# A change to a kernel

A Trainium2 kernel in raw Bass for eight cores. Each change is traced through the code before it is run; then its result is given, and at the end why.

## The inputs

The reference program's inputs, by name, type and shape, before any split over the cores:

~~~text
x: float32 [2, 512, 128]
cond_1024: float32 [2, 128]
L0_cond_w_q: float32 [128, 128]
L0_cond_b_q: float32 [128]
L0_cond_w_k: float32 [128, 128]
L0_cond_b_k: float32 [128]
L0_cond_w_v: float32 [128, 128]
L0_cond_b_v: float32 [128]
L0_cond_w_o: float32 [128, 128]
L0_cond_b_o: float32 [128]
L0_cond_w_f1: float32 [128, 512]
L0_cond_b_f1: float32 [512]
L0_cond_w_f2: float32 [512, 128]
L0_cond_b_f2: float32 [128]
L0_cond_w_ada: float32 [128, 768]
L0_cond_b_ada: float32 [768]
L0_ffn_wqkv: float32 [2, 128, 1536]
L0_ffn_q_scale: float32 [2, 64]
L0_ffn_k_scale: float32 [2, 64]
L0_ffn_wo: float32 [2, 512, 128]
L0_ffn_ln_g: float32 [2, 128]
L0_ffn_ln_b: float32 [2, 128]
L0_ffn_w1: float32 [2, 128, 682]
L0_ffn_b1: float32 [2, 682]
L0_ffn_w2: float32 [2, 341, 128]
L0_ffn_b2: float32 [2, 128]
~~~

## The kernel

This version passes the check below. Parts that the changes do not touch are left out, as marked.

~~~python
import math
from contextlib import ExitStack
import concourse.bass as bass
from concourse import mybir
F32 = mybir.dt.float32
F16 = mybir.dt.float16
BF16 = mybir.dt.bfloat16
I32 = mybir.dt.int32
ALU = mybir.AluOpType
ACT = mybir.ActivationFunctionType
AXX = mybir.AxisListType.X
P = 128
CORES_PER_BATCH = 4
WARM = 14
WIN = 64
QK_SCALE = 8.0
HALO = 2 * (WIN + 2)
EPS = 1e-7
MAX_TANH = 0.99998998641967773438
MAX_ARTANH = 0.5 * math.log((1 + MAX_TANH) / (1 - MAX_TANH))
EXP_SCALE_BITS = 12
RSQRT_MAGIC = 0x5F1A3FF9
RSQRT_A1, RSQRT_B1 = -3.1810379028320312, 2.9611756801605225
RSQRT_A2, RSQRT_B2 = -0.677375078201294, 0.9602981805801392
SMALL_NORM = 1 / 32
SMALL_RATIO = math.atanh(SMALL_NORM) / SMALL_NORM
# ... lines 27 to 45 left out
def adaln_ffn_kernel(nc, x, ada_pack, eye_pack, pre_pack, post_pack, local_pack, layer_pack, out):
    S, D = x.shape
    T = S // P
    TQ = LOCAL_TILES
# ... lines 50 to 62 left out
    with ExitStack() as ctx:
        def sb(name, shape, dt=F32):
            return ctx.enter_context(nc.sbuf_tensor(name, shape, dt))
        bank = ctx.enter_context(nc.psum_tensor("bank", [P, 8, 512], F32))
        def bk(i, n=512, at=0):
            return bank[:, i, at:at + n]
# ... lines 69 to 89 left out
        pick = parts["pick"].rearrange("p (a n) -> p a n", a=2)
        masks = parts["masks"]
        shift = parts["shift"].rearrange("p (k m) -> p k m", k=3)
        wqkv = [parts["wqkv", l] for l in range(DEPTH)]
        wqk_half = [parts["wqk_half", l] for l in range(DEPTH)]
        wo = [parts["wo", l].rearrange("p (c n) -> p c n", n=D) for l in range(DEPTH)]
        w1 = [parts["w1", l] for l in range(DEPTH)]
        w2 = [parts["w2", l].rearrange("p (c n) -> p c n", n=D) for l in range(DEPTH)]
        b1 = [parts["b1", l].rearrange("p (k c) -> p k c", k=2) for l in range(DEPTH)]
        ln = [parts["ln", l] for l in range(DEPTH)]
        b2 = [parts["b2", l] for l in range(DEPTH)]
# ... lines 101 to 106 stand in the diff
        def carve(at, pattern, dt=F32, **sizes):
            n = math.prod(sizes.values()) // (4 // mybir.dt.size(dt))
            a = room[:, at[0]:at[0] + n]
            at[0] += n
            return (a if dt == F32 else a.bitcast(dt)).rearrange(f"p ({pattern}) -> p {pattern}", **sizes)
        in_attention, in_layers = [0], [0]
        x_in = sb("x_in", [P, T, D])
        cond_rep = sb("cond_rep", [P, P])
        ada_col = sb("ada_col", [P, 2])
        ada_row = sb("ada_row", [P, 4, D])
        bn6 = sb("bn6", [P, T, 12])
        mean_var = sb("mean_var", [P, T, 2])
        sml = sb("sml", [P, 32, T])
# ... lines 120 to 159 left out
        qk_inv = sb("qk_inv", [P, 2 * WIN])
        q_inv = sb("q_inv", [P, NW * PAIRS])
        v_loc = sb("v_loc", [P, NW, LH, LD + 1])
        q_loc = sb("q_loc", [P, PAIRS, QN])
        k_loc = sb("k_loc", [P, PAIRS, SQ])
        less_max = sb("less_max", [P, NW, PAIRS])
        less_logit = sb("less_logit", [P, NW, PAIRS])
        p_loc = sb("p_loc", [P, NW, PAIRS, P])
        pT_loc = sb("pT_loc", [P, NW, PAIRS, P])
        o_den = sb("o_den", [P, NW, PAIRS])
        o_loc = sb("o_loc", [P, NW, PAIRS, LD])
# ... lines 171 to 177 stand in the diff
        ls_mm lmax_s lp_s lpT_mm lpT_act lpT_dve lpv_mm lo_s loT_mm loT_s lwo_mm lx1_s lsh_mm lhn_s lhT_mm lhT_act lhT_dve lg_mm la_mm lgate_s lff_s lf2_mm""".split()
        q = {n: ctx.enter_context(nc.semaphore(n)) for n in names}
        ADA, ROW, XT, NORMS = 7, 0, (6, 1), 7
        QKV = (2, 3, 4, 5)
        IDLE = 5
        KT, QT = (0, 2, 4, 5), (6, 7)
        TURN, HEADS_T = 6, 5
        WO, H2T, Z, ZN, Z2 = 7, 4, (0, 1, 2, 3), (6, 7), (4, 5)
        of_tile = [range(4 * t, 4 * t + 4) for t in range(TQ)]
        each = lambda i: [of_tile[t][i] for t in range(TQ)]
# ... lines 188 to 196 left out
        def twice(a):
            return a.rearrange("p t h d -> p (t h) d").unsqueeze(2).to_broadcast([P, a.shape[1] * H, 2, HD])
# ... lines 199 to 211 left out
            for t in range(TQ):
                sp.wait_ge(q["x_s"], DEPTH * TQ + t + 1)
                sp.dma_start(out[t * P:(t + 1) * P, :], x_layer[:, DEPTH, t, :]).then_inc(q["out_s"], 16)
            sp.wait_ge(q["out_s"], 16 * TQ)
        @block.gpsimd
        def _(pool):
            pool_v = nc.gpsimd
            pool_v.memset(q_pad[:, :, :, :].rearrange("p g j t -> p (g j t)").bitcast(I32), 0).then_inc(q["zero_s"], 1)
            pool_v.memset(v_aug[:, :, :, :], 0.0).then_inc(q["zero_s"], 1)
            pool.wait_ge(q["zero_s"], 2)
# ... lines 222 to 232 stand in the diff
                to = u_kv[:, t, :, :, :].rearrange("p i h d -> p (i h d)")
                pool_v.tensor_tensor(to, to, b_kvq[:, 0:2 * D], ALU.add).then_inc(q["u_pool"], 1)
            pool.wait_ge(q["zero_s"], 3)
            pool.wait_ge(q["head_s"], 1)
            kv_f = factor[:, 0:2 * T * H].rearrange("p (t i h) -> p t i h", t=T, i=2)
            for t in range(T):
                pool_v.tensor_tensor(v_aug[:, t, :, 0:HD], u_kv[:, t, 1, :, :],
                                     kv_f[:, t, 1, :].unsqueeze(2).to_broadcast([P, H, HD]), ALU.mult).then_inc(q["v_s"], 1)
            pool.wait_ge(q["high_s"], 3)
            ks = four(k_split[:, T // 2:])
            pool_v.tensor_tensor(ks[:, :, 1:4:2, :], twice(k_f[:, T // 2:]), ks[:, :, 0:3:2, :], ALU.subtract).then_inc(q["late_split_s"], 1)
            pool.wait_ge(q["local_in"], 16)
            for l in range(DEPTH):
                for x in range(2):
# ... lines 247 to 252 stand in the diff
                    pool_v.tensor_tensor(k_rot[:, r, :], k_terms[:, r, 0, :], k_terms[:, r, 1, :], ALU.add).then_inc(q["lkrot_s"], 1)
                for r in range(PAIRS):
                    pool.wait_ge(q["lqterms_s"], l * PAIRS + r + 1)
                    pool_v.tensor_tensor(q_loc[:, r, :], q_terms[:, r, 0, :], q_terms[:, r, 1, :], ALU.add).then_inc(q["lqrot_s"], 1)
                for t in range(TQ):
                    half = slice(WIN, P) if t == 0 else slice(0, WIN)
# ... lines 259 to 264 stand in the diff
            def stay_awake(spare, n):
                for _ in range(n):
                    mm(bk(spare), warm[:, :], warm[:, :].unsqueeze(1).to_broadcast([P, 4, P]), start=True, stop=True)
            pe.wait_ge(q["warm_s"], 1)
            stay_awake(QKV[0], WARM)
            pe.wait_ge(q["ada_in"], 16)
            for k in range(2):
                last = mm(bank[:, ADA, k:k + 1], w_ada[:, k * D:(k + 1) * D], parts["cond"], start=True, stop=True)
            last.then_inc(q["ada_mm"], 1)
            pe.wait_ge(q["cond_rep_s"], 1)
            mm(bk(ROW), cond_rep[:, :], w_ada[:, 2 * D:6 * D], start=True, stop=True).then_inc(q["ada_mm"], 1)
            stay_awake(QKV[0], 6)
            pe.wait_ge(q["eye_in"], 16)
            for t in range(T):
                pe.wait_ge(q["xn_s"], t + 1)
                tr(bank[:, XT[t // 2], t % 2 * P:(t % 2 + 1) * P], xn[:, t, :], eye_f).then_inc(q["xT_mm"], 1)
            pe.wait_ge(q["pre_in"], 16)
            def project_in(t):
                pe.wait_ge(q["hT_s"], t // 2 + 1)
                n = 3 * D if t < TQ else 2 * D
                mm(bk(QKV[t], n), hT[:, t * P:(t + 1) * P], w_kvq[:, 0:n], start=True, stop=True).then_inc(q["qkv_mm"], 1)
            project_in(0)
            for i, half in enumerate((1, 0)):
                pe.wait_ge(q["hsq_s"], i + 1)
                for t in range(half * T // 2, (half + 1) * T // 2):
                    last = mm(bank[:, NORMS, 16 + t:17 + t], hT_sq[:, t * P:(t + 1) * P], ones_col[:, :], start=True, stop=True)
            last.then_inc(q["hn_mm"], 1)
            for t in range(1, T):
                project_in(t)
            for step, n in ((1, 6), (TQ, 21)):
                pe.wait_ge(q["u_s"], step)
                stay_awake(XT[0], n)
            pe.wait_ge(q["head_s"], 1)
            stay_awake(XT[0], 10)
            pe.wait_ge(q["eyes"], 1)
            for split, to, n, done in ((q_split, QT, TQ, "qT_mm"), (k_split, KT, T, "kT_mm")):
                for t in range(n):
                    if t < T // 2:
                        pe.wait_ge(q["split_s"], 1 if split is q_split else 2)
                    else:
                        pe.wait_ge(q["late_split_s"], 1)
                    for g in range(G):
                        last = tr(bank[:, to[t], :].bitcast(F16)[:, g * P:(g + 1) * P],
                                  split[:, t, 4 * g:4 * g + 4, :, :].rearrange("p a b c -> p (a b c)"), eye_h[:, :])
                    last.then_inc(q[done], 1)
                stay_awake(XT[1], 2 if split is q_split else 4)
            def scores(n):
# ... lines 312 to 321 left out
                for hp in range(2):
                    two = slice(64 * hp, 64 * hp + 64)
                    last = mm(bk(2 * (n % 2) + hp, 2 * width), k_T[two, g, kt * P:(kt + 1) * P],
                              q_pad[two, g, 2 * hp:2 * hp + 2, first:first + width], start=True, stop=True)
                last.then_inc(q["scores_mm"], 1)
            def weigh(n):
# ... lines 328 to 330 left out
                if n == 0:
                    pe.wait_ge(q["v_s"], T)
                if kt == 0 and u >= 2:
                    pe.wait_ge(q["oraw_s"], u - 1)
                for j in range(4):
                    last = mm(bank[32 * j:32 * j + 32, 4 + u % 2, 0:width], v_aug[:, kt, 4 * g + j, :],
# ... lines 337 to 368 left out
            pe.wait_ge(q["tanh_in"], 1)
            stay_awake(IDLE, 24)
            pe.wait_ge(q["ln_num"], 2)
            stay_awake(IDLE, 24)
            for t in range(TQ):
                pe.wait_ge(q["h2_s"], t + 1)
                last = tr(bank[:, H2T, t * P:(t + 1) * P], xn[:, t, :], eye_f)
# ... lines 376 to 384 left out
            def z_norm(c):
                pe.wait_ge(q["zsq_s"], c + 1)
                for t in range(TQ):
                    last = mm(bk(ZN[t], 1), z_sq[:, c, t * P:(t + 1) * P], ones_col[:, :], start=(c == 0), stop=(c == FC - 1))
# ... lines 389 to 398 left out
            pe.wait_ge(q["tanh_in"], 2)
# ... lines 400 to 408 left out
            def keys(l, r):
# ... lines 410 to 413 left out
                for i, w in enumerate((wqkv, wqk_half)):
                    last = mm(bk(L_K[r], SQ, i * SQ), w[l][:, INNER + r * P:INNER + (r + 1) * P], hs_T[:, :], start=True, stop=True)
                last.then_inc(q["lk_mm"], 1)
            def queries(l, r):
                for i, w in enumerate((wqkv, wqk_half)):
# ... lines 419 to 423 left out
            def key_norms(l):
                pe.wait_ge(q["lkterms_s"], l * PAIRS + L_K.index(L_KN) + 1)
                for r in range(PAIRS):
                    pe.wait_ge(q["lksq_s"], l * PAIRS + r + 1)
                    for c in range(SQ // WIN):
                        last = mm(bank[32 * c:32 * c + 32, L_KN, 0:WIN], gather[:, r, :], k_sq[:, r, c * WIN:(c + 1) * WIN],
                                  start=(r == 0), stop=(r == PAIRS - 1), skip_group_check=True)
                last.then_inc(q["lkn_mm"], 1)
            def query_norms(l):
                for r in range(PAIRS):
                    pe.wait_ge(q["lqsq_s"], l * PAIRS + r + 1)
                    for c in range(P // 32):
                        at = min(c, NW - 1) * WIN
                        last = mm(bank[32 * c:32 * c + 32, L_KN, WIN:2 * WIN], gather[:, r, :], q_sq[:, r, at:at + WIN],
# ... lines 438 to 447 left out
            def query_scales(l):
                pe.wait_ge(q["lkterms_s"], l * PAIRS + L_K.index(L_QI) + 1)
                for a in range(2):
                    last = mm(bank[WIN * a:WIN * a + WIN, L_QI, 0:NW * PAIRS], qk_inv[:, WIN:2 * WIN], pick[:, a, :],
                              start=True, stop=True, skip_group_check=True)
                last.then_inc(q["lpick_mm"], 1)
            def window_mask(l, j):
# ... lines 455 to 458 left out
                mm(bk(W_S[j]), eye_b[:, :], mask_b[:, j, :].unsqueeze(1).to_broadcast([P, PAIRS, P]), start=True, stop=False)
            def window_scores(l, j):
                pe.wait_ge(q["lqrot_s"], (l + 1) * PAIRS)
                pe.wait_ge(q["lkeys_s"], l * SQ // WIN + j + 2)
                for r in range(PAIRS):
                    for a in range(2):
                        head = slice(WIN * a, WIN * a + WIN)
                        last = mm(bank[head, W_S[j], r * P:(r + 1) * P], q_loc[head, r, j * WIN:(j + 1) * WIN],
                                  k_loc[head, r, j * WIN:j * WIN + P], start=False, stop=(r == PAIRS - 1))
                last.then_inc(q["ls_mm"], 1)
            def window_transpose(l, j):
                for r in range(PAIRS):
                    pe.wait_ge(q["lp_s"], (l * NW + j) * PAIRS + r + 1)
                    last = tr(bank[:, W_PT[j], r * P:(r + 1) * P], p_loc[:, j, r, :], eye_f)
                last.then_inc(q["lpT_mm"], 1)
            def window_values(l, j):
# ... lines 475 to 482 left out
                for r in range(PAIRS):
                    for a in range(2):
                        last = mm(bank[WIN * a:WIN * a + WIN, W_PV[j], r * (LD + 1):(r + 1) * (LD + 1)],
# ... lines 486 to 488 left out
            def window_out(l, j):
                pe.wait_ge(q["lo_s"], l * NW + j + 1)
                for r in range(2):
                    last = tr(bank[:, W_OT[j], r * P:(r + 1) * P],
# ... lines 493 to 510 left out
            def up(l, t, to, at, done):
                pe.wait_ge(q[("lhT_act", "lhT_dve")[t]], l + 1)
                for c, (c0, cn) in enumerate(HC):
                    last = mm(bank[0:cn, to[t], c * P:(c + 1) * P], w1[l][:, at + c0:at + c0 + cn], hT[:, t * P:(t + 1) * P], start=True, stop=True)
                last.then_inc(q[done], 1)
            def down(l, t):
                for c, (c0, cn) in enumerate(HC):
# ... lines 518 to 564 left out
        def _(act):
            ac = nc.scalar.activation
            def logs(step, n):
                act.wait_ge(q["ln_num"], step)
                ac(sml[:, 2, 0:n], sml[:, 0, 0:n], ACT.Ln, bias=ones_col[:, 0:1], scale=1.0)
                ac(sml[:, 3, 0:n], sml[:, 0, 0:n], ACT.Ln, bias=ones_col[:, 0:1], scale=-1.0).then_inc(q["ln_den"], 1)
            def tanh(step):
                act.wait_ge(q["tanh_in"], step)
                ac(sml[:, 9, 0:TQ], sml[:, 8, 0:TQ], ACT.Tanh).then_inc(q["tanh_s"], 1)
            nc.scalar.preload_act_table(ACT.Ln)
            logs(1, T)
            act.wait_ge(q["ada_s"], 1)
            act.wait_ge(q["xT_mm"], T)
            for half in (1, 0):
                if half == 0:
                    act.wait_ge(q["hT_s"], 1)
                ac(hT_sq[:, half * S // 2:(half + 1) * S // 2], bk(XT[half], S // 2), ACT.Square,
                   scale=ada_col[:, 1:2], bias=ada_col[:, 0:1]).then_inc(q["hsq_s"], 1)
            act.wait_ge(q["cut_s"], 1)
            for t in range(TQ, T):
                act.wait_ge(q["qkv_mm"], t + 1)
                ac(u_kv[:, t, :, :, :].rearrange("p i h d -> p (i h d)"), bk(QKV[t], 2 * D), ACT.Copy, scale=sml[:, 7, t:t + 1]).then_inc(q["ucut_s"], 1)
            for t in range(T):
                if t < TQ:
                    act.wait_ge(q["u_s"], t + 1)
                else:
                    act.wait_ge(q["u_pool"], t - TQ + 1)
                if t < TQ:
                    ac(u_sq[:, t, 2 * D:], u_q[:, t, :, :].rearrange("p h d -> p (h d)"), ACT.Square)
                ac(u_sq[:, t, 0:2 * D], u_kv[:, t, :, :, :].rearrange("p i h d -> p (i h d)"), ACT.Square).then_inc(q["usq_s"], 1)
            nc.scalar.preload_act_table(ACT.Exp)
            act.wait_ge(q["kq_f_s"], 1)
            ac(four(q_split)[:, :, 0:2, :], twice(q_f), ACT.Copy).then_inc(q["high_s"], 1)
            for half in range(T // 2):
                ts_ = slice(2 * half, 2 * half + 2)
                act.wait_ge(q["kq_f_s"], 2 + half)
                ac(four(k_split[:, ts_])[:, :, 0:3:2, :], twice(k_f[:, ts_]), ACT.Copy).then_inc(q["high_s"], 1)
# ... lines 602 to 609 left out
            for n in range(NS):
# ... lines 611 to 614 left out
                ac(probs[:, n % 3, :, 0:width], bank[:, 2 * (n % 2):2 * (n % 2) + 2, 0:width], ACT.Exp,
                   scale=2.0 ** (-2 * EXP_SCALE_BITS) / math.sqrt(HD)).then_inc(q["probs_s"], 1)
            act.wait_ge(q["gated_s"], TQ)
            for t in range(TQ):
                last = ac(junk_act[:, t, :], bank[:, WO, t * P:(t + 1) * P], ACT.Square, accum_out=sml[:, 10, t:t + 1])
# ... lines 620 to 628 left out
            for t in range(TQ):
                last = ac(junk_act[:, 2 + t, :], a_sb[:, t, :], ACT.Square, accum_out=sml[:, 10, t:t + 1])
# ... lines 631 to 662 left out
            def gate(l, t):
                act.wait_ge(q["lg_mm"], l * TQ + t + 1)
                for c, (c0, cn) in enumerate(HC):
                    ac(gate_T[0:cn, c, t * P:(t + 1) * P], bank[0:cn, F_GATE[t], c * P:(c + 1) * P], ACT.Gelu,
# ... lines 667 to 690 left out
        def _(dve):
            v = nc.vector
            chain = [0]
            def mark(ins):
                chain[0] += 1
                ins.then_inc(q["dve_step"], 1)
                return chain[0]
            def after(step):
                dve.wait_ge(q["dve_step"], step)
            def link(ins):
                after(mark(ins))
            def tt(o, a, b, op):
                link(v.tensor_tensor(o, a, b, op))
            def ts(o, a, s1, op0, s2=None, op1=ALU.bypass):
                link(v.tensor_scalar(o, a, s1, s2, op0, op1))
            def stt(o, a, sc, b, op0, op1):
                link(v.scalar_tensor_tensor(o, a, sc, b, op0, op1))
            def rsqrt_parts(y, a, meanwhile=()):
                n = math.prod(a.shape[1:])
                like = a.shape[1:]
                f, u, w = (root[:, i, 0:n] if len(like) == 1 else root[:, i, 0:n].rearrange("p (k t) -> p k t", k=like[0]) for i in range(3))
                ts(y.bitcast(I32), a.bitcast(I32), -0.5, ALU.mult, float(RSQRT_MAGIC), ALU.add)
                if n == TQ:
                    for t in range(TQ):
                        last = v.scalar_tensor_tensor(f[:, t:t + 1], y[:, t:t + 1], y[:, t:t + 1], a[:, t:t + 1], ALU.mult, ALU.mult)
                    link(last)
                else:
                    tt(f, y, y, ALU.mult)
                    tt(f, f, a, ALU.mult)
                for step in meanwhile:
                    step()
                v.scalar_tensor_tensor(u, f, RSQRT_A1, f, ALU.add, ALU.mult)
                stt(w, f, RSQRT_A2, f, ALU.add, ALU.mult)
                return u, w
            def rsqrt(y, a, meanwhile=()):
# ... lines 726 to 748 stand in the diff
                    if written:
                        after(written[t])
                    steps.append(mark(v.bn_stats(bn6[:, t, 0:6], src[:, t, :])))
                for t in range(n):
                    after(steps[t])
                    steps[t] = mark(v.bn_aggr(mean_var[:, t, :], bn6[:, t, 0:6]))
                return steps
            def inverse_std(n, step, moments_at, meanwhile=None):
                r = lambda k: sml[:, k, 0:n]
                K = 2 * SMALL_RATIO
                for t in range(n):
                    after(moments_at[t])
# ... lines 761 to 772 stand in the diff
                stt(r(6), r(6), 1e-6, r(6), ALU.mult, ALU.mult)
                if meanwhile:
                    meanwhile()
                dve.wait_ge(q["ln_den"], step)
                tt(r(5), r(2), r(3), ALU.subtract)
# ... lines 778 to 785 stand in the diff
            moments_at = moments(x_in, T)
            def adaln_columns():
                dve.wait_ge(q["ada_mm"], 1)
                tt(ada_col[:, :], bk(ADA, 2), parts["b_ada"][:, 0:2], ALU.add)
                v.tensor_scalar(ada_col[:, 1:2], ada_col[:, 1:2], 1.0, None, ALU.add).then_inc(q["ada_s"], 1)
            inverse_std(T, 1, moments_at)
            for t in range(T):
                v.tensor_scalar(xn[:, t, :], x_in[:, t, :], mean_var[:, t, 0:1], sml[:, 4, t:t + 1], ALU.subtract, ALU.mult).then_inc(q["xn_s"], 1)
            adaln_columns()
            dve.wait_ge(q["ada_s"], 1)
            for half in range(2):
                dve.wait_ge(q["xT_mm"], (half + 1) * T // 2)
                if half:
                    dve.wait_ge(q["hsq_s"], 1)
                v.tensor_scalar(hT[:, half * S // 2:(half + 1) * S // 2], bk(XT[half], S // 2), ada_col[:, 1:2], ada_col[:, 0:1],
                                ALU.mult, ALU.add).then_inc(q["hT_s"], 1)
            dve.wait_ge(q["ada_mm"], 2)
            dve.wait_ge(q["pre_in"], 16)
# ... lines 804 to 811 stand in the diff
            def head_squares(t):
                dve.wait_ge(q["usq_s"], t + 1)
                last = v.tensor_reduce(kv2[:, t, :, :].rearrange("p i h -> p (i h)"), u_sq[:, t, 0:2 * D].rearrange("p (h d) -> p h d", d=HD), AXX, ALU.add)
                if t < TQ:
                    last = v.tensor_reduce(q2[:, t, :], u_sq[:, t, 2 * D:].rearrange("p (h d) -> p h d", d=HD), AXX, ALU.add)
                return last
            for t in range(TQ):
                dve.wait_ge(q["qkv_mm"], t + 1)
                f = sml[:, 7, t:t + 1]
                if t < TQ:
                    v.scalar_tensor_tensor(u_q[:, t, :, :].rearrange("p h d -> p (h d)"), bk(QKV[t], D, 2 * D), f, b_kvq[:, 2 * D:], ALU.mult, ALU.add)
                v.scalar_tensor_tensor(u_kv[:, t, :, :, :].rearrange("p i h d -> p (i h d)"), bk(QKV[t], 2 * D), f, b_kvq[:, 0:2 * D],
                                       ALU.mult, ALU.add).then_inc(q["u_s"], 1)
            for t in range(T):
                last = head_squares(t)
            link(last)
            link(v.tensor_reduce(norm2[:, n_heads:], norm2[:, 0:n_heads].rearrange("p (i h) -> p i h", h=H), AXX, ALU.add))
            ts(norm2[:, :], norm2[:, :], EPS * EPS, ALU.max)
            rsqrt(factor[:, :], norm2[:, :])
            ts(factor[:, n_heads:], factor[:, n_heads:], RATIO * MAX_ARTANH, ALU.mult, RATIO, ALU.min)
            hf = factor[:, 0:n_heads].rearrange("p (i h) -> p i h", h=H)
            v.scalar_tensor_tensor(hf, hf, MAX_ARTANH, factor[:, n_heads:].unsqueeze(2).to_broadcast([P, n_all, H]),
                                   ALU.mult, ALU.min).then_inc(q["head_s"], 1)
            dve.wait_ge(q["head_s"], 1)
            kv_f = factor[:, 0:2 * T * H].rearrange("p (t i h) -> p t i h", t=T, i=2)
            q_ff = factor[:, 2 * T * H:n_heads].rearrange("p (t h) -> p t h", t=TQ)
            v.scalar_tensor_tensor(q_f[:, :, :, :].rearrange("p t h d -> p (t h) d"), u_q[:, :, :, :].rearrange("p t h d -> p (t h) d"),
                                   2.0 ** EXP_SCALE_BITS, q_ff.rearrange("p t h -> p (t h)").unsqueeze(2).to_broadcast([P, TQ * H, HD]),
                                   ALU.mult, ALU.mult).then_inc(q["kq_f_s"], 1)
            for half in range(T // 2):
                for t in (2 * half, 2 * half + 1):
                    last = v.scalar_tensor_tensor(k_f[:, t, :, :], u_kv[:, t, 0, :, :], 2.0 ** EXP_SCALE_BITS,
                                                  kv_f[:, t, 0, :].unsqueeze(2).to_broadcast([P, H, HD]), ALU.mult, ALU.mult)
                last.then_inc(q["kq_f_s"], 1)
            dve.wait_ge(q["high_s"], 1)
            qs = four(q_split)
            v.tensor_tensor(qs[:, :, 2:4, :], twice(q_f), qs[:, :, 0:2, :], ALU.subtract).then_inc(q["split_s"], 1)
            dve.wait_ge(q["high_s"], 2)
            ks = four(k_split[:, 0:2])
            v.tensor_tensor(ks[:, :, 1:4:2, :], twice(k_f[:, 0:2]), ks[:, :, 0:3:2, :], ALU.subtract).then_inc(q["split_s"], 1)
# ... lines 852 to 869 left out
            for u, (g, first, width) in enumerate(UNITS):
# ... lines 871 to 880 left out
                link(v.reciprocal(over, results[:, :, :, HD]))
                v.tensor_tensor(o_tok[:, tiles, 4 * g:4 * g + 4, :], results[:, :, :, 0:HD],
                                over.unsqueeze(3).to_broadcast([P, width // P, 4, HD]), ALU.mult).then_inc(q["otok_s"], 1)
            heads_T(1)
            def mobius_step(a, i_gate, x_old, x_new, step, signal=None):
                r = lambda k: sml[:, k, 0:TQ]
                for t in range(TQ):
                    if step == 2:
                        dve.wait_ge(q["a_s"], t + 1)
                    v.tensor_tensor(w_sb[:, t, :], a[:, t, :], ada_row[:, i_gate, :], ALU.mult).then_inc(q["gated_s"], 1)
                for t in range(TQ):
                    dve.wait_ge(q["gated_s"], (step - 1) * TQ + t + 1)
                    for i, (k, b) in enumerate(((11, w_sb[:, t, :]), (12, x_old[:, t, :]))):
                        last = v.tensor_tensor_reduce(out=junk[:, 2 * t + i, :], in0=w_sb[:, t, :], in1=b, scale=1.0, scalar=0.0,
                                                      op0=ALU.mult, op1=ALU.add, accum_out=sml[:, k, t:t + 1])
                link(last)
# ... lines 897 to 912 stand in the diff
                v.tensor_tensor(r(11), r(9), r(9), ALU.mult)
                of_w = mark(v.tensor_tensor(r(15), r(19), r(9), ALU.mult))
                dots = [mark(v.tensor_scalar(col(16, t), col(9, t), col(12, t), 1.0, ALU.mult, ALU.add)) for t in range(TQ)]
                for t in range(TQ):
                    after(dots[t])
                    under = mark(v.scalar_tensor_tensor(col(18, t), col(11, t), col(13, t), col(16, t), ALU.mult, ALU.add))
                v.tensor_tensor(r(14), r(16), r(11), ALU.add)
                after(of_w)
                terms = [mark(v.tensor_scalar(w_sb[:, t, :], w_sb[:, t, :], col(15, t), None, ALU.mult)) for t in range(TQ)]
                after(under)
                ts(r(18), r(18), EPS, ALU.max)
                v.reciprocal(r(20), r(18))
                sums = []
                for t in range(TQ):
                    after(terms[t])
                    sums.append(mark(v.scalar_tensor_tensor(w_sb[:, t, :], x_old[:, t, :], col(14, t), w_sb[:, t, :], ALU.mult, ALU.add)))
                steps = []
                for t in range(TQ):
                    after(sums[t])
                    last = v.tensor_scalar(x_new[:, t, :], w_sb[:, t, :], col(20, t), None, ALU.mult)
                    if signal:
                        last.then_inc(q[signal], 1)
# ... lines 935 to 938 left out
            x_mid_at = mobius_step(bk(WO, SQ).rearrange("p (t d) -> p t d", d=D), 0, x_in, x_mid, 1)
            moments_at = moments(x_mid, TQ, x_mid_at)
            def centre():
                for t in range(TQ):
                    v.scalar_tensor_tensor(xn[:, t, :], x_mid[:, t, :], mean_var[:, t, 0:1], ada_row[:, 2, :], ALU.subtract, ALU.mult)
            inverse_std(TQ, 2, moments_at, centre)
            shifted = [mark(v.scalar_tensor_tensor(xn[:, t, :], xn[:, t, :], sml[:, 4, t:t + 1], ada_row[:, 1, :], ALU.mult, ALU.add))
                       for t in range(TQ)]
            for t in range(TQ):
                after(shifted[t])
# ... lines 949 to 964 stand in the diff
            mobius_step(a_sb[:, :, :], 3, x_mid, x_layer[:, 0], 2, "x_s")
            step_of = [0] * TQ
            def done(t, ins):
                step_of[t] = mark(ins)
            def ready(t):
                after(step_of[t])
            scratch = lambda t, i, n: root[:, i, WIN * t:WIN * t + n]
            def guess(t, y, a):
                ready(t)
                done(t, v.tensor_scalar(y.bitcast(I32), a.bitcast(I32), -0.5, float(RSQRT_MAGIC), ALU.mult, ALU.add))
            def quadratics(t, n):
                ready(t)
                f, u, w = (scratch(t, i, n) for i in range(3))
                v.scalar_tensor_tensor(u, f, RSQRT_A1, f, ALU.add, ALU.mult)
                done(t, v.scalar_tensor_tensor(w, f, RSQRT_A2, f, ALU.add, ALU.mult))
            def first_quadratic(t, y, n):
                ready(t)
                u = scratch(t, 1, n)
                done(t, v.scalar_tensor_tensor(u, u, RSQRT_B1, y, ALU.add, ALU.mult))
            def second_quadratic(t, y, n):
                ready(t)
                done(t, v.scalar_tensor_tensor(y, scratch(t, 2, n), RSQRT_B2, scratch(t, 1, n), ALU.add, ALU.mult))
# ... lines 987 to 997 left out
            def square_of_guess(t, y, n):
                ready(t)
                done(t, v.tensor_tensor(scratch(t, 0, n), y, y, ALU.mult))
            def miss_of_guess(t, a, n):
                ready(t)
                done(t, v.tensor_tensor(scratch(t, 0, n), scratch(t, 0, n), a, ALU.mult))
            def lengths(l):
# ... lines 1005 to 1007 left out
                done(0, v.tensor_scalar(qk_norm[:, :], bk(L_KN, n), 1e-24, None, ALU.max))
                guess(0, qk_inv[:, :], qk_norm[:, :])
                square_of_guess(0, qk_inv[:, :], n)
                miss_of_guess(0, qk_norm[:, :], n)
                quadratics(0, n)
                first_quadratic(0, qk_inv[:, :], n)
                ready(0)
                v.scalar_tensor_tensor(qk_inv[:, :], scratch(0, 2, n), RSQRT_B2, scratch(0, 1, n), ALU.add, ALU.mult).then_inc(q["lqkinv_s"], 1)
# ... lines 1016 to 1024 left out
            def window_max(l, j):
                dve.wait_ge(q["ls_mm"], l * NW + j + 1)
                S4 = bk(W_S[j]).rearrange("p (r c) -> p r c", r=PAIRS)
                link(v.tensor_reduce(less_max[:, j, :], S4, AXX, ALU.max, negate=True))
# ... lines 1029 to 1033 left out
            def window_normalise(l, j):
                dve.wait_ge(q["lpv_mm"], l * NW + j + 1)
                O4 = bk(W_PV[j], PAIRS * (LD + 1)).rearrange("p (r d) -> p r d", r=PAIRS)
                link(v.reciprocal(o_den[:, j, :], O4[:, :, LD]))
                v.tensor_tensor(o_loc[:, j, :, :], O4[:, :, 0:LD], o_den[:, j, :].unsqueeze(2).to_broadcast([P, PAIRS, LD]),
                                ALU.mult).then_inc(q["lo_s"], 1)
            col = lambda k, t: sml[:, k, t:t + 1]
            def add_attention(l, t):
                dve.wait_ge(q["lwo_mm"], l * TQ + t + 1)
                v.tensor_tensor(x_between[:, l, t, :], x_layer[:, l, t, :], bk(W_WO[t], P, 3 * P), ALU.add).then_inc(q["lx1_s"], 1)
            def early_features(l, t):
                dve.wait_ge(q["lx1_s"], l * TQ + t + 1)
                v.bn_stats(bn6[:, t, 0:6], x_between[:, l, t, 0:64])
                v.tensor_copy(xn[:, t, 0:64], x_between[:, l, t, 0:64])
            def late_features(l, t):
                dve.wait_ge(q["lsh_mm"], l * TQ + t + 1)
                done(t, v.bn_stats(bn6[:, t, 6:12], bk(F_UP[t], 64)))
            def moments_of(t):
                ready(t)
                done(t, v.bn_aggr(mean_var[:, t, :], bn6[:, t, :]))
# ... lines 1054 to 1065 stand in the diff
                done(t, v.tensor_tensor(to, x_between[:, l, t, :], b2[l], ALU.add))
                if l == DEPTH - 1:
                    ready(t)
                    done(t, v.tensor_tensor(to, to, x_in[:, t, :], ALU.add))
            def gated(l, t):
                dve.wait_ge(q["la_mm"], l * TQ + t + 1)
                for c, (c0, cn) in enumerate(HC):
                    dve.wait_ge(q["lgate_s"], (l * TQ + t) * NH + c + 1)
                    to = gate_T[0:cn, c, t * P:(t + 1) * P]
                    v.scalar_tensor_tensor(to, bank[0:cn, F_HID[t], c * P:(c + 1) * P], b1[l][0:cn, 0, c:c + 1], to,
                                           ALU.add, ALU.mult).then_inc(q["lff_s"], 1)
            def add_feed_forward(l, t):
                ready(t)
                to = x_layer[:, l + 1, t, :]
# ... lines 1080 to 1086 stand in the diff
                    key_terms(l, r)
                for r in range(PAIRS):
                    query_terms(l, r)
                lengths(l)
                for c in range(SQ // WIN):
                    unit_keys(l, c)
                query_scales(l)
                window_max(l, 0)
                window_max(l, 1)
                window_max(l, 2)
                for j in range(2):
                    window_probs_T(l, j)
                for j in range(NW):
                    window_normalise(l, j)
                add_attention(l, 0)
                early_features(l, 0)
# ... lines 1103 to 1124 stand in the diff
                v.tensor_scalar(hT[:, P:SQ], bk(F_HT[1], P), ln[l][:, 0:1], ln[l][:, 1:2], ALU.mult, ALU.add).then_inc(q["lhT_dve"], 1)
                residual(l, 1)
                gated(l, 0)
                gated(l, 1)
                add_feed_forward(l, 0)
                add_feed_forward(l, 1)
def _constants(first, S):
    import numpy as np
    f = np.float32
    n = LOCAL_TILES * P
    half = np.arange(0, LOCAL_DIM, 2, dtype=f)
# ... lines 1136 to 1140 left out
    power = (t - S // 2) / f(WIN // 2)
    sc = (base[None, :] ** power[:, None]).astype(f)
# ... lines 1143 to 1172 left out
def kernel(**inputs):
# ... lines 1174 to 1179 left out
    B, S, D = x.shape
# ... lines 1181 to 1224 left out
    args = [nc.dram_tensor(f"in_{n}", maps[0][n].shape, _mybir.dt.from_np(maps[0][n].dtype), kind="ExternalInput").ap()
# ... lines 1226 to 1229 left out
    out = [results[i]["out_0"][n_local - n:] for i, n in enumerate(own)]
    return np.concatenate(out).reshape(B, S, D)
~~~

## The check

Each version is built for the chip and then run in the instruction-level simulator with its race detector on. The run must end, and the outputs must be finite and agree with the reference within bounds. A version can fail by a data race, a semaphore race, a deadlock, NaN or inf, wrong values, a read of memory that it has not written, or a refusal by the build. The simulator fills memory that was never written with NaN and refuses most reads of bytes that still belong to an earlier tile.

## Change 1, to the kernel above

~~~diff
--- before.py
+++ after.py
@@ -101,6 +101,7 @@
         eye_h = sb("eye_h", [P, P], F16)
         eye_b = sb("eye_b", [P, P], BF16)
         mask_b = sb("mask_b", [P, NW, P], BF16)
+        half_powers = sb("half_powers", [P, 2])
         ones_col = sb("ones_col", [P, 1])
         warm = sb("warm", [P, P], F16)
         room = sb("room", [P, 9 * 1024])
@@ -171,7 +172,7 @@
         oT_loc = sb("oT_loc", [P, TQ, 2, 2, P])
         gate_T = sb("gate_T", [P, NH, SQ])
         names = """warm_s x_in_s ada_in eye_in pre_in post_in local_in layer_in_0 layer_in_1 out_s eyes zero_s
-        cond_rep_s ada_mm ada_s dve_step ln_num ln_den xn_s xT_mm hT_s hsq_s hn_mm cut_s ucut_s u_pool qkv_mm u_s usq_s head_s v_s kq_f_s high_s split_s late_split_s
+        cond_rep_s ada_mm ada_s dve_step ln_num ln_den xn_s xT_mm hT_s hsq_s hn_mm square_s root_s power_s lvar_s lstd_s cut_s ucut_s u_pool qkv_mm u_s usq_s head_s v_s kq_f_s high_s split_s late_split_s
         qT_mm kT_mm qT_act qT_dve kT_act kT_dve scores_mm probs_s pv_mm oraw_s oturn_mm otok_s oT_mm oT_s wo_mm asq_s gated_s tanh_in tanh_s a_s
         h2_s h2T_mm h2T_s z_mm z_s zsq_s zn_mm z2_mm x_s rope_s
         lT_mm lT_act lT_dve lk_mm lq_mm lv_mm lksq_s lqsq_s lkterms_s lqterms_s lkrot_s lqrot_s lkn_mm lqn_mm lqkinv_s lkb_mm lkeys_s lpick_mm lqinv_s lv_s lvmid_s
@@ -222,11 +223,26 @@
             pool_v.memset(v_aug[:, :, :, HD:HD + 1], RATIO).then_inc(q["zero_s"], 1)
             pool_v.memset(oT_loc[:, 0, :, :, :], 0.0).then_inc(q["zero_s"], 1)
             pool_v.memset(v_loc[:, :, :, LD:LD + 1], 1.0).then_inc(q["zero_s"], 1)
+            powers = {}
+            for i, power in enumerate((-0.5, 0.5)):
+                powers[power] = half_powers[:, i:i + 1]
+                pool_v.memset(powers[power], power).then_inc(q["power_s"], 1)
+            pool.wait_ge(q["power_s"], 2)
+            def few_roots(y, a, power):
+                like = a.shape[1:]
+                exponent = powers[power] if len(like) == 1 else powers[power].unsqueeze(2)
+                pool_v.tensor_tensor(y, a, exponent.to_broadcast([P, *like]), ALU.pow).then_inc(q["root_s"], 1)
+            pool.wait_ge(q["square_s"], 1)
+            few_roots(sml[:, 4, 0:T], sml[:, 1, 0:T], 0.5)
             pool.wait_ge(q["ada_in"], 16)
             pool_v.tensor_copy(cond_rep[:, :], parts["cond"].to_broadcast([P, P])).then_inc(q["cond_rep_s"], 1)
             pool.wait_ge(q["eye_in"], 16)
             pool_v.tensor_copy(eye_h[:, :], eye_f).then_inc(q["eyes"], 1)
             pool_v.tensor_copy(eye_b[:, :], eye_f).then_inc(q["eyes"], 1)
+            pool.wait_ge(q["square_s"], 2)
+            few_roots(sml[:, 4, 0:T], sml[:, 1, 0:T], -0.5)
+            pool.wait_ge(q["square_s"], 3)
+            few_roots(sml[:, 7, 0:T], sml[:, 6, 0:T], -0.5)
             pool.wait_ge(q["pre_in"], 16)
             for t in range(TQ, T):
                 pool.wait_ge(q["ucut_s"], t - TQ + 1)
@@ -247,6 +263,17 @@
                     for k in range(2):
                         pool_v.tensor_scalar(rope_l[l][x][:, k, :], rope[x][:, k, :], scales[:, l, 2 * x + k:2 * x + k + 1], None,
                                              ALU.mult).then_inc(q["rope_s"], 1)
+            pool.wait_ge(q["square_s"], 4)
+            few_roots(sml[:, 16:18, 0:TQ], sml[:, 14:16, 0:TQ], -0.5)
+            pool.wait_ge(q["square_s"], 5)
+            few_roots(sml[:, 4, 0:TQ], sml[:, 1, 0:TQ], 0.5)
+            pool.wait_ge(q["square_s"], 6)
+            few_roots(sml[:, 4, 0:TQ], sml[:, 1, 0:TQ], -0.5)
+            for step in (7, 8):
+                pool.wait_ge(q["square_s"], step)
+                few_roots(sml[:, 7, 0:TQ], sml[:, 6, 0:TQ], -0.5)
+            pool.wait_ge(q["square_s"], 9)
+            few_roots(sml[:, 16:18, 0:TQ], sml[:, 14:16, 0:TQ], -0.5)
             for l in range(DEPTH):
                 for r in range(PAIRS):
                     pool.wait_ge(q["lkterms_s"], l * PAIRS + r + 1)
@@ -259,6 +286,9 @@
                     pool.wait_ge(q["lqrot_s"], (l + 1) * PAIRS)
                     pool.wait_ge(q["lv_s"], l * TQ + t + 1)
                     pool_v.tensor_copy(v_loc[half, 1, :, 0:LD], v_loc[half, 2 * t, :, 0:LD]).then_inc(q["lvmid_s"], 1)
+                for t in range(TQ):
+                    pool.wait_ge(q["lvar_s"], l * TQ + t + 1)
+                    pool_v.tensor_tensor(sml[:, 5, t:t + 1], sml[:, 1, t:t + 1], powers[-0.5], ALU.pow).then_inc(q["lstd_s"], 1)
         @block.tensor
         def _(pe):
             mm, tr = nc.tensor.matmul, nc.tensor.transpose
@@ -726,23 +756,19 @@
                 u, w = rsqrt_parts(y, a, meanwhile)
                 stt(u, u, RSQRT_B1, y, ALU.add, ALU.mult)
                 stt(y, w, RSQRT_B2, u, ALU.add, ALU.mult)
-            def rsqrt_times(y, a, by, meanwhile=()):
-                u, w = rsqrt_parts(y, a, meanwhile)
-                v.scalar_tensor_tensor(u, u, RSQRT_B1, y, ALU.add, ALU.mult)
-                stt(w, w, RSQRT_B2, by, ALU.add, ALU.mult)
-                tt(y, u, w, ALU.mult)
-            def cut(y, a, signal=None):
-                u, w = rsqrt_parts(y, a)
-                v.scalar_tensor_tensor(u, u, RSQRT_B1, y, ALU.add, ALU.mult)
-                ts(w, w, RSQRT_B2, ALU.add, MAX_ARTANH, ALU.mult)
-                if a.shape[1] == TQ:
-                    for t in range(TQ):
-                        last = v.scalar_tensor_tensor(y[:, t:t + 1], u[:, t:t + 1], w[:, t:t + 1], ones_col[:, :], ALU.mult, ALU.min)
-                    link(last)
+            squares = [0]
+            def squares_out(ins):
+                squares[0] += 1
+                ins.then_inc(q["square_s"], 1)
+            def roots_in():
+                dve.wait_ge(q["root_s"], squares[0])
+            def cut(y, signal=None):
+                roots_in()
+                if signal:
+                    v.tensor_scalar(y, y, MAX_ARTANH, 1.0, ALU.mult, ALU.min).then_inc(q[signal], 1)
+                    dve.wait_ge(q[signal], 1)
                 else:
-                    tt(y, u, w, ALU.mult)
-                    v.tensor_scalar(y, y, 1.0, None, ALU.min).then_inc(q[signal], 1)
-                    dve.wait_ge(q[signal], 1)
+                    ts(y, y, MAX_ARTANH, ALU.mult, 1.0, ALU.min)
             def moments(src, n, written=None):
                 steps = []
                 for t in range(n):
@@ -761,12 +787,12 @@
                     m = mean_var[:, t, 0:1]
                     last = v.scalar_tensor_tensor(sml[:, 0, t:t + 1], m, m, mean_var[:, t, 1:2], ALU.mult, ALU.add)
                 link(last)
+                squares_out(v.tensor_scalar(r(1), r(0), float(D), SMALL_NORM ** 2, ALU.mult, ALU.max))
                 v.tensor_scalar(r(13), r(0), float(D), None, ALU.mult)
-                v.tensor_scalar(r(6), r(0), float(D), SMALL_NORM ** 2, ALU.mult, ALU.min)
-                ts(r(1), r(0), float(D), ALU.mult, SMALL_NORM ** 2, ALU.max)
-                series = (lambda: v.scalar_tensor_tensor(r(6), r(6), 3.75, r(6), ALU.add, ALU.mult),)
-                rsqrt_times(r(4), r(1), r(1), series)
-                v.tensor_scalar(r(6), r(6), -4 / 45 * K, K, ALU.mult, ALU.add)
+                ts(r(6), r(0), float(D), ALU.mult, SMALL_NORM ** 2, ALU.min)
+                v.scalar_tensor_tensor(r(6), r(6), 3.75, r(6), ALU.add, ALU.mult)
+                ts(r(6), r(6), -4 / 45 * K, ALU.mult, K, ALU.add)
+                roots_in()
                 v.tensor_scalar(r(0), r(4), MAX_TANH, None, ALU.min).then_inc(q["ln_num"], 1)
                 dve.wait_ge(q["ln_num"], step)
                 tt(r(6), r(6), r(0), ALU.mult)
@@ -778,8 +804,9 @@
                 tt(r(4), r(5), r(5), ALU.mult)
                 for t in range(n):
                     last = v.tensor_scalar(sml[:, 1, t:t + 1], sml[:, 4, t:t + 1], mean_var[:, t, 1:2], sml[:, 6, t:t + 1], ALU.mult, ALU.add)
-                link(last)
-                rsqrt_times(r(4), r(1), r(5))
+                squares_out(last)
+                roots_in()
+                tt(r(4), r(4), r(5), ALU.mult)
             v.memset(warm[:, :], 1.0).then_inc(q["warm_s"], 1)
             v.memset(ones_col[:, :], 1.0)
             dve.wait_ge(q["x_in_s"], 16)
@@ -804,8 +831,8 @@
             tt(ada_row[:, :, :].rearrange("p k d -> p (k d)"), bk(ROW), parts["b_row"], ALU.add)
             v.tensor_scalar(ada_row[:, 2, :], ada_row[:, 2, :], 1.0, None, ALU.add)
             dve.wait_ge(q["hn_mm"], 1)
-            ts(sml[:, 6, :], bk(NORMS, T, 16), EPS * EPS, ALU.max)
-            cut(sml[:, 7, :], sml[:, 6, :], "cut_s")
+            squares_out(v.tensor_scalar(sml[:, 6, :], bk(NORMS, T, 16), EPS * EPS, None, ALU.max))
+            cut(sml[:, 7, :], "cut_s")
             norms = lambda a: a[:, 0:n_heads]
             kv2 = norm2[:, 0:2 * T * H].rearrange("p (t i h) -> p t i h", t=T, i=2)
             q2 = norm2[:, 2 * T * H:n_heads].rearrange("p (t h) -> p t h", t=TQ)
@@ -897,16 +924,12 @@
                 dve.wait_ge(q["asq_s"], step)
                 two = lambda k: sml[:, k:k + 2, 0:TQ]
                 col = lambda k, t: sml[:, k, t:t + 1]
-                ts(two(14), two(10), EPS * EPS, ALU.max)
-                complement = (lambda: v.tensor_scalar(r(19), r(13), -1.0, 1.0, ALU.mult, ALU.add),)
-                u, w = rsqrt_parts(two(16), two(14), complement)
-                v.scalar_tensor_tensor(u, u, RSQRT_B1, two(16), ALU.add, ALU.mult)
-                v.tensor_scalar(r(20), w[:, 0, :], RSQRT_B2, MAX_ARTANH, ALU.add, ALU.mult)
-                stt(r(21), w[:, 1, :], RSQRT_B2, r(15), ALU.add, ALU.mult)
-                v.tensor_tensor(r(20), r(20), u[:, 0, :], ALU.mult)
-                v.tensor_tensor(r(21), r(21), u[:, 1, :], ALU.mult)
-                stt(r(17), w[:, 1, :], RSQRT_B2, u[:, 1, :], ALU.add, ALU.mult)
-                v.scalar_tensor_tensor(r(8), r(20), 1.0, r(21), ALU.min, ALU.mult).then_inc(q["tanh_in"], 1)
+                squares_out(v.tensor_scalar(two(14), two(10), EPS * EPS, None, ALU.max))
+                v.tensor_scalar(r(19), r(13), -1.0, 1.0, ALU.mult, ALU.add)
+                roots_in()
+                v.tensor_scalar(r(20), r(16), MAX_ARTANH, 1.0, ALU.mult, ALU.min)
+                tt(r(21), r(15), r(17), ALU.mult)
+                v.tensor_tensor(r(8), r(20), r(21), ALU.mult).then_inc(q["tanh_in"], 1)
                 v.scalar_tensor_tensor(r(12), r(12), 2.0, r(17), ALU.mult, ALU.mult)
                 tt(r(19), r(19), r(17), ALU.mult)
                 dve.wait_ge(q["tanh_s"], step)
@@ -949,16 +972,16 @@
                 last = v.tensor_tensor_reduce(out=junk[:, 4 + t, :], in0=xn[:, t, :], in1=xn[:, t, :], scale=1.0, scalar=0.0,
                                               op0=ALU.mult, op1=ALU.add, accum_out=sml[:, 6, t:t + 1])
             link(last)
-            ts(sml[:, 6, 0:TQ], sml[:, 6, 0:TQ], EPS * EPS, ALU.max)
-            cut(sml[:, 7, 0:TQ], sml[:, 6, 0:TQ])
+            squares_out(v.tensor_scalar(sml[:, 6, 0:TQ], sml[:, 6, 0:TQ], EPS * EPS, None, ALU.max))
+            cut(sml[:, 7, 0:TQ])
             for t in range(TQ):
                 v.tensor_scalar(xn[:, t, :], xn[:, t, :], sml[:, 7, t:t + 1], None, ALU.mult).then_inc(q["h2_s"], 1)
             for c in range(FC):
                 dve.wait_ge(q["z_mm"], c + 1)
                 v.tensor_scalar(z_T[:, c, :], bk(Z[c], SQ), b_f1[:, c:c + 1], None, ALU.add).then_inc(q["z_s"], 1)
             dve.wait_ge(q["zn_mm"], 1)
-            ts(sml[:, 6, 0:TQ], bank[:, ZN[0]:ZN[-1] + 1, 0], EPS * EPS, ALU.max)
-            cut(sml[:, 7, 0:TQ], sml[:, 6, 0:TQ])
+            squares_out(v.tensor_scalar(sml[:, 6, 0:TQ], bank[:, ZN[0]:ZN[-1] + 1, 0], EPS * EPS, None, ALU.max))
+            cut(sml[:, 7, 0:TQ])
             dve.wait_ge(q["z2_mm"], 1)
             for t in range(TQ):
                 v.scalar_tensor_tensor(a_sb[:, t, :], bk(Z2[t], D), sml[:, 7, t:t + 1], b_f2, ALU.mult, ALU.add).then_inc(q["a_s"], 1)
@@ -1054,12 +1077,9 @@
                 v.tensor_copy(xn[:, t, 64:D], bk(F_UP[t], 64))
             def variance(t):
                 ready(t)
-                done(t, v.tensor_scalar(col(1, t), mean_var[:, t, 1:2], 1e-5, None, ALU.add))
-            def miss(t):
-                ready(t)
-                done(t, v.scalar_tensor_tensor(scratch(t, 0, 1), col(5, t), col(5, t), col(1, t), ALU.mult, ALU.mult))
+                v.tensor_scalar(col(1, t), mean_var[:, t, 1:2], 1e-5, None, ALU.add).then_inc(q["lvar_s"], 1)
             def centre_and_scale(l, t):
-                ready(t)
+                dve.wait_ge(q["lstd_s"], l * TQ + t + 1)
                 v.tensor_scalar(xn[:, t, :], xn[:, t, :], mean_var[:, t, 0:1], col(5, t), ALU.subtract, ALU.mult).then_inc(q["lhn_s"], 1)
             def residual(l, t):
                 to = x_layer[:, l + 1, t, :]
@@ -1080,7 +1100,6 @@
                 dve.wait_ge(q["lf2_mm"], l * TQ + t + 1)
                 v.tensor_tensor(to, to, bk(F_OUT[t], D, SQ), ALU.add).then_inc(q["x_s"], 1)
             dve.wait_ge(q["rope_s"], 4 * DEPTH)
-            one = 1
             for l in range(DEPTH):
                 second_tokens(l)
                 for r in range(PAIRS):
@@ -1103,22 +1122,12 @@
                 late_features(l, 0)
                 moments_of(0)
                 variance(0)
-                guess(0, col(5, 0), col(1, 0))
-                miss(0)
+                centre_and_scale(l, 0)
                 add_attention(l, 1)
                 early_features(l, 1)
-                quadratics(0, one)
-                first_quadratic(0, col(5, 0), one)
                 late_features(l, 1)
-                second_quadratic(0, col(5, 0), one)
                 moments_of(1)
                 variance(1)
-                centre_and_scale(l, 0)
-                guess(1, col(5, 1), col(1, 1))
-                miss(1)
-                quadratics(1, one)
-                first_quadratic(1, col(5, 1), one)
-                second_quadratic(1, col(5, 1), one)
                 centre_and_scale(l, 1)
                 residual(l, 0)
                 dve.wait_ge(q["lhT_mm"], (l + 1) * TQ)
~~~

### Trace

1. Hunks in order.
- Setup: adds `half_powers` [P,2] and semaphores `square_s root_s power_s lvar_s lstd_s`.
- Pool, early part: two memsets, then roots for squares 1, 2 and 3 on sml rows 1, 4, 6, 7.
- Pool, before the layers: roots for squares 4 to 9 on rows 14:16 to 16:18, 1 to 4, 6 to 7.
- Pool, end of each layer: `lvar_s` wait, row 5 from row 1, `lstd_s`.
- DVE helpers: `rsqrt_times` goes, `cut` is rewritten, `squares_out` and `roots_in` are new.
- `inverse_std`: rows 0, 1, 4, 6, 13, in two hunks.
- Callers of `cut`: row 6 to row 7, three times.
- `mobius_step`: rows 8, 14 to 17, 19 to 21.
- Local layers: `miss` goes, `variance` signals `lvar_s`, `centre_and_scale` waits `lstd_s`, and the guess and quadratic calls go.

2. `half_powers` first. Columns 0 and 1 get -0.5 and 0.5, each memset increments `power_s`, and `pool.wait_ge(q["power_s"], 2)` stands before the first `few_roots`. Its readers are all on Pool after that wait. It holds 8 bytes per partition. The reads are written and ordered.

3. Do the counts of squares agree on both engines? DVE calls run: `inverse_std(T, 1)` gives 1 and 2, the norms cut 3, `mobius_step` 1 gives 4, `inverse_std(TQ, 2)` gives 5 and 6, the two FFN cuts 7 and 8, `mobius_step` 2 gives 9. Pool waits 1, 2, 3, then 4, 5, 6, (7, 8), 9. The rows match too: 4 is 14:16 to 16:18, 5 is row 1 at power 0.5, 6 is row 1 at -0.5, 7 and 8 are row 6 to row 7, 9 is 14:16 again. `roots_in` waits `root_s` for the same running count, and only Pool increments it. No count is out.

4. Can Pool's single in-order queue lock up? Square 1 comes from `inverse_std`, which needs x_in and the DVE only. After it Pool waits `ada_in` and `eye_in`, both input DMA counts, before square 2. Square 2 needs `ln_den`, from ACT's `logs(1, T)`, which waits only `ln_num`. Square 3 follows `hn_mm`; PE reaches it through `cond_rep_s` and `eye_in`, signalled on Pool before square 3. ACT's `ucut_s` needs `cut_s`, which DVE sends after square 3, and Pool waits `ucut_s` after serving it. Between there and square 4 Pool waits `zero_s`, `head_s`, `high_s` and `local_in`, none of which needs a later root on the printed lines. The layer part: per l, Pool does `lkterms_s`, `lqterms_s`, `lv_s`, then `lvar_s`; DVE issues variance only after key and query work. No cycle shows.

5. Pool versus DVE on row 4: at square 2 Pool overwrites `sml[:, 4, 0:T]`, which the row-1 loop reads. The increment is on `last` of that loop, and the Vector queue is FIFO, as the Trainium skill's PSUM page states, so the earlier columns precede it. At square 5 the old readers of row 4, the `xn` writes, stand far earlier in that queue. Row 1 is rewritten by DVE only after `roots_in`. The cross-engine handoffs hold.

6. Now the same-engine order in `inverse_std`. The new lines are:
`ts(r(6), r(0), float(D), ALU.mult, SMALL_NORM ** 2, ALU.min)`
`v.scalar_tensor_tensor(r(6), r(6), 3.75, r(6), ALU.add, ALU.mult)`
`ts(r(6), r(6), -4 / 45 * K, ALU.mult, K, ALU.add)`
`ts` is `link(v.tensor_scalar(...))`, and `link` is `after(mark(ins))`: it waits after its own instruction, not before it. The first `ts` is therefore complete before the second line starts. Does anything wait between the second and third? The second is a bare `v.scalar_tensor_tensor` with no mark and no increment. The third reads row 6 at once and writes it in place.

7. What did the removed code put there? The `series` step ran inside `rsqrt_parts` as `meanwhile`, followed by the bare u quadratic and `stt(w, ...)`, which links; then `rsqrt_times` linked its own `stt` and `tt`. Only then came `v.tensor_scalar(r(6), r(6), -4 / 45 * K, ...)`. The removed waits were what ordered row 6.

8. Could FIFO issue order be enough? The Trainium skill's VectorE page says the DRAIN does not make a same-engine read-after-write safe: with no semaphore between two consecutive operations, stale data was measured. FIFO order of completion in step 5 concerned a waiter on a later semaphore; here no wait stands between writer and reader. First trip: T = 4, columns 0:4 of row 6, written then read by the next instruction. The call with n = TQ repeats it on columns 0:2. The pair is unordered on every schedule.

9. Other new DVE neighbours, for the same question. `cut` reads row 7 after `roots_in` and then links, or waits its signal. In `mobius_step`, row 19 is bare, but `tt(r(21), ...)` links after it and row 20 before row 8 reads row 20; row 19 is read later still. `tt(r(4), r(4), r(5), ...)` follows `roots_in`, and row 5 was linked earlier. These close.

10. Local layers: `variance` waits `ready(t)` for the aggregate and increments `lvar_s`; Pool waits `l * TQ + t + 1`, raises row 1 to -0.5 and increments `lstd_s`; `centre_and_scale` waits the same number. For l = 0 the values are 1, 2; for l = 1 they are 3, 4. Column 5 is rewritten at l = 1 only after a later DVE increment than its l = 0 reader. That path is ordered.

11. Legality of `ALU.pow` in a Pool `tensor_tensor`: all operands are in SBUF, so the PSUM rule is kept. The Trainium skill does not say whether this engine has the op, and no printed line refuses it. The bases are floored or positive variances, so NaN is not expected.

12. Weighing: the certain fault is the unwaited read of row 6 in the first `inverse_std`, met near the start of the kernel. A build refusal over `pow` remains possible but has no supporting line. The forecast is a data race on `sml[:, 6, 0:T]` between the bare `scalar_tensor_tensor` and the `tensor_scalar` behind it.

Verdict before the run: it fails with a data race (chance of passing: 7 in 100).

### Result

The version failed with a data race.

~~~text
RaceCondition: Single-core race (core 0)
READ(sml) without proper synchronization with prior op WRITE(sml) which is DVE instruction #18, but this READ is only synchronized with DVE instructions through #17.
Prior Instruction I-1385 : DVE TensorScalarPtr wait:S[dve_step]>=10 out=[dt.float32@sml_set+24:[[128, 128], [1, 4]]] in=[dt.float32@sml_set+24:[[128, 128], [1, 4]], 3.75, dt.float32@sml_set+24:[[128, 128], [1, 4]]] op0=AluOpType.add reverse0=False op1=AluOpType.mult reverse1=False apply_transpose=False is_tensor_scalar_addr=False is_scalar_tensor_tensor=True is_tensor_tensor_scan=False negate_second_output=False 
Current Instruction I-1386 : DVE TensorScalarPtr out=[dt.float32@sml_set+24:[[128, 128], [1, 4]]] in=[dt.float32@sml_set+24:[[128, 128], [1, 4]], -0.1778356820802389, 2.0006514234026875] op0=AluOpType.mult reverse0=False op1=AluOpType.add reverse1=False apply_transpose=False is_tensor_scalar_addr=False is_scalar_tensor_tensor=False is_tensor_tensor_scan=False negate_second_output=False  update:S[dve_step]++1
~~~

## Trying a fix

Step 6 found this fault. I-1385 (DVE instruction #18) is the bare `scalar_tensor_tensor` with 3.75; its `dve_step` >= 10 wait covers #17, the first `ts`. I-1386 is the second `ts`. The 3.75 write needs its own link; no other printed pair shows the slip.

~~~diff
--- before.py
+++ after.py
@@ -791,5 +791,5 @@
                 v.tensor_scalar(r(13), r(0), float(D), None, ALU.mult)
                 ts(r(6), r(0), float(D), ALU.mult, SMALL_NORM ** 2, ALU.min)
-                v.scalar_tensor_tensor(r(6), r(6), 3.75, r(6), ALU.add, ALU.mult)
+                stt(r(6), r(6), 3.75, r(6), ALU.add, ALU.mult)
                 ts(r(6), r(6), -4 / 45 * K, ALU.mult, K, ALU.add)
                 roots_in()
~~~

`stt` marks the write of row 6 and waits for it before the next `ts` reads, in both calls of `inverse_std`. Later `dve_step` targets come from the same running counter, so they shift with it, and no memory is added. What remains is a fault hidden behind this early one: the values of `ALU.pow` on Pool, or a wait of Pool's queue that rests on left-out lines. The printed handoffs all close, so passing is likely. Chance of passing: 86 in 100.

The patched version passed the check.

The pass confirms the cause: with the 3.75 line linked, the check passes and no second fault appears; the patched version was not run on a chip. The patch cures the fault, because `stt` puts a `dve_step` wait between the write of row 6 and its reader in both calls of `inverse_std`. It keeps the whole change and adds one wait per call, on a pair that needs it.

## Why change 1 failed

The Trainium skill's VectorE page says that the DRAIN does not make a same-engine read-after-write safe; for this check a wait or an explicit drain that covers the write has to stand between the two. Before the change the linked steps of `rsqrt_parts` and `rsqrt_times` supplied it. Stale reads were measured on trn2 for other pairs of consecutive operations, so the risk on a chip is real, but no run here shows stale values for this four-column pair.

The trace in hindsight. The forecast was right, and by the real cause. Step 6 decided it: it read `link` as waiting after its own instruction and found no wait between the two accesses to row 6. Step 7 rightly named the removed linked calls as the former protection.

Step 9 holds: `tt(r(21), ...)` follows the bare writes of rows 19 and 20, and its wait stands before row 8 reads row 20. Step 4 has one false clause: it says that `eye_in`, like `cond_rep_s`, is signalled on Pool. `eye_in` is an input DMA count, as the same step says earlier, and Pool only waits for it; the finding that no cycle shows does not turn on this.

The doubt in step 11 over `ALU.pow` on Pool is settled for the build and simulator only, as the patched version keeps it and passes. Step 4 rested partly on left-out lines; the pass shows no deadlock there.

To carry over. When a change removes linked Vector instructions that stood between a bare write and its reader, check that a wait that covers the write, directly or through a later instruction, or an explicit drain still lies between the two, because a helper that waits after its own instruction does not order its own instruction behind the one before it.
